# A change to a kernel

A Trainium2 kernel in Tile for eight cores. Each change is traced through the code before it is run; then its result is given, and at the end why.

## The inputs

From the reference program:

~~~python
kernel_name = 'mk_vit_tower_cls_d1_tok_img1024_r4_2f946e'
~~~

The reference program's inputs, by name, type and shape, before any split over the cores:

~~~text
x: bfloat16 [64, 3, 96, 96]
cls_tok: bfloat16 [1, 1, 256]
L0_tok_W: bfloat16 [768, 256]
L0_tok_b: bfloat16 [256]
L0_attn_norm1_w: bfloat16 [256]
L0_attn_norm1_b: bfloat16 [256]
L0_attn_wq: bfloat16 [256, 256]
L0_attn_bq: bfloat16 [256]
L0_attn_wk: bfloat16 [256, 256]
L0_attn_bk: bfloat16 [256]
L0_attn_wv: bfloat16 [256, 256]
L0_attn_bv: bfloat16 [256]
L0_attn_wg: bfloat16 [256, 256]
L0_attn_bg: bfloat16 [256]
L0_attn_wo: bfloat16 [256, 256]
L0_attn_bo: bfloat16 [256]
L0_attn_gn_w: bfloat16 [256]
L0_attn_gn_b: bfloat16 [256]
L0_attn_norm2_w: bfloat16 [256]
L0_attn_norm2_b: bfloat16 [256]
L0_attn_w_in: bfloat16 [256, 1364]
L0_attn_b_in: bfloat16 [1364]
L0_attn_w_out: bfloat16 [682, 256]
L0_attn_b_out: bfloat16 [256]
L0_ffn_gate_w: bfloat16 [64, 256]
L0_ffn_gate_bias: bfloat16 [64]
L0_ffn_eg_w: bfloat16 [64, 128, 256]
L0_ffn_eu_w: bfloat16 [64, 128, 256]
L0_ffn_ed_w: bfloat16 [64, 256, 128]
L0_ffn_sg_w: bfloat16 [256, 256]
L0_ffn_su_w: bfloat16 [256, 256]
L0_ffn_sd_w: bfloat16 [256, 256]
~~~

## The kernel

This version passes the check below. Parts that the changes do not touch are left out, as marked.

~~~python
import numpy as np
from concourse import bass, mybir
BF, F16, F32 = mybir.dt.bfloat16, mybir.dt.float16, mybir.dt.float32
ACT = mybir.ActivationFunctionType
ALU = mybir.AluOpType
AX = mybir.AxisListType
EPS = 1e-5
TILES = [(0, 111), (112, 111), (224, 74)]
FCH = [(j * 128, min(128, 682 - j * 128)) for j in range(6)]
T = 298
def input_shard_spec():
    ax = ("core_a", "core_b", "hbm")
    return {"x": (ax, None, None, None), "L0_ffn_eg_w": (ax, None, None), "L0_ffn_eu_w": (ax, None, None),
            "L0_ffn_ed_w": (ax, None, None)}
def _consts():
    import ml_dtypes
    ident = np.eye(128, dtype=np.float32)
    gamma = 1.0 - 2.0 ** (-5.0 - np.arange(16))
    tok = np.arange(111)
    img, pos = tok // 37, tok % 37
    diff = pos[None, :] - pos[:, None]
    ok = (img[None, :] == img[:, None]) & (diff >= 0)
    D = np.zeros((128, 4, 2, 2, 111), np.float32)
    for r in range(4):
        for ch in range(2):
            for par in range(2):
                h = ch * 8 + r * 2 + par
                D[:111, r, ch, par, :] = np.where(ok, 0.25 * gamma[h] ** np.maximum(diff, 0), 0.0)
    ind = np.zeros((2, 111), np.float32)
    ind[0, pos == 0] = 1.0
    ind[1, pos != 0] = 1.0
    par = np.zeros((128, 2), np.float32)
    p = np.arange(128)
    par[(p // 16) % 2 == 0, 0] = 1.0
    par[(p // 16) % 2 == 1, 1] = 1.0
    bf = ml_dtypes.bfloat16
    e64 = np.arange(64, dtype=np.float32)
    slot = e64 % 8 // 2 * 16 + e64 // 8 * 2 + e64 % 2
    lists = np.zeros((128, 130), np.float32)
    lists[:64] = np.concatenate([(slot[:, None] > slot[None, :]).astype(np.float32), np.ones((64, 64), np.float32), slot[:, None],
                                 slot[:, None]], 1)
    fl = np.zeros((128, 68), np.float32)
    fl[:64, 0:64] = e64[None, :]
    fl[:64, 64] = e64
    fl[:, 65:67] = par
    indp = np.zeros((128, 176), np.float32)
    indp[0, 112:] = slot + 1.0
    indp[:2, :111] = ind
    raw = lambda a, dt: np.ascontiguousarray(a.astype(dt)).view(np.uint16)
    blob = np.concatenate([raw(ident, bf), raw(ident, np.float16), raw(lists, bf), raw(indp, bf), raw(fl, np.float32)], 1)
    return dict(blob=blob.view(bf), D=D.reshape(128, -1).astype(np.float16))
def kernel(tc, ins, outs):
    nc = tc.nc
    out = outs[0]
    C = {k: nc.inline_tensor(v, name="cst_" + k) for k, v in _consts().items()}
    w = {k.replace("L0_attn_", "").replace("L0_ffn_", "").replace("L0_", ""): v for k, v in ins.items()}
    from contextlib import ExitStack
    ENG = mybir.EngineType
    I32 = mybir.dt.int32
    with ExitStack() as es:
        cp = es.enter_context(tc.tile_pool(name="const", bufs=1))
        sp = es.enter_context(tc.tile_pool(name="work", bufs=1))
        dp = es.enter_context(tc.tile_pool(name="dram", bufs=1, space=bass.MemoryType.DRAM))
        def load(eng, shape, src, name, dt=BF):
            t = cp.tile(shape, dt, name=name)
            eng.dma_start(out=t[:], in_=src)
            return t
        epst = cp.tile([128, 2], F32, name="epst")
        nc.vector.memset(epst[:, 0:1], EPS)
        nc.vector.memset(epst[:, 1:2], EPS * EPS)
        zero = cp.tile([128, 256], BF, name="zero")
        nc.vector.memset(zero[:], 0.0)
        xs = cp.tile([96, 3, 8, 96], BF, name="xs", tag="xs")
        xv = w["x"].rearrange("b c (g py) w -> c b g (py w)", py=8)
        blob = cp.tile([128, 698], BF, name="blob")
        tokw = cp.tile([128, 6, 256], BF, name="tokw")
        tv = w["tok_W"].rearrange("(k p) e -> p k e", p=128)
        for c in range(3):
            nc.sync.dma_start(out=xs[:, c].rearrange("p py w -> p (py w)"), in_=xv[c])
            if c == 0:
                nc.sync.dma_start(out=blob[:, 0:698], in_=C["blob"][:, :])
        nc.sync.dma_start(out=tokw[:], in_=tv)
        identb, identh = blob[:, 0:128], blob[:, 128:256].bitcast(F16)
        lists, ind = blob[0:64, 256:386], blob[0:2, 386:498]
        slotrow, iot, par = blob[0:1, 498:562], blob[0:64, 562:692].bitcast(F32), blob[:, 692:696].bitcast(F32)
        clsb = cp.tile([2, 256], BF, name="clsb")
        nc.sync.dma_start(out=clsb[0:1, :], in_=w["cls_tok"].rearrange("a b e -> (a b) e"))
        nc.sync.dma_start(out=clsb[1:2, :], in_=w["tok_b"][None, :])
        vecs = [cp.tile([32, 128], BF, name=f"vecs{a}") for a in range(2)]
        for t in vecs:
            nc.gpsimd.memset(t[:], 0.0)
        VI = {}
# ... lines 93 to 102 left out
        for k, off in (("bu", 0), ("bgg", 682)):
            nc.gpsimd.dma_start(out=vecs[1][row:row + 5, :], in_=w["b_in"][off:off + 640].rearrange("(a p) -> a p", p=128))
            nc.gpsimd.dma_start(out=vecs[1][row + 5:row + 6, 0:42], in_=w["b_in"][off + 640:off + 682][None, :])
            VI[k] = 32 + row
            row += 6
        rows = cp.tile([1, 3, 256], BF, name="rows")
        W = {}
        wen = cp.tile([128, 8, 3, 256], BF, name="wen", tag="big")
        def load_experts(a, b):
            nc.sync.dma_start(out=wen[:, a:b, 0, :], in_=w["eg_w"][a:b].rearrange("l i h -> i l h"))
            nc.sync.dma_start(out=wen[:, a:b, 1, :], in_=w["eu_w"][a:b].rearrange("l i h -> i l h"))
            nc.sync.dma_start(out=wen[:, a:b, 2, :], in_=w["ed_w"][a:b].rearrange("l (p k) i -> p l (k i)", k=2))
        W["wv"] = load(nc.sync, [128, 2, 256], w["wv"].rearrange("(k p) e -> p k e", p=128), "wv")
        load_experts(0, 2)
        for k in ["wq", "wk", "wg"]:
            W[k] = load(nc.sync, [128, 2, 256], w[k].rearrange("(k p) e -> p k e", p=128), k)
        nc.sync.dma_start(out=rows[:, 0, :], in_=w["bv"][None, :])
        load_experts(2, 4)
        Dm = load(nc.sync, [128, 4, 444], C["D"][:, :].rearrange("p (r f) -> p r f", r=4), "Dm", F16)
        load_experts(4, 8)
        W["wo"] = load(nc.sync, [128, 2, 256], w["wo"].rearrange("(k p) e -> p k e", p=128), "wo")
        nc.sync.dma_start(out=rows[:, 1, :], in_=w["bo"][None, :])
        w_in = load(nc.sync, [128, 2, 1364], w["w_in"].rearrange("(k p) e -> p k e", p=128), "w_in")
        w_out = cp.tile([128, 6, 256], BF, name="w_out")
        nc.sync.dma_start(out=w_out[:, 0:5, :], in_=w["w_out"][0:640, :].rearrange("(k p) e -> p k e", p=128))
        nc.sync.dma_start(out=w_out[0:42, 5, :], in_=w["w_out"][640:682, :])
        nc.sync.dma_start(out=rows[:, 2, :], in_=w["b_out"][None, :])
        gw = load(nc.sync, [64, 256], w["gate_w"][:, :], "gw")
        gbias = cp.tile([128, 64], BF, name="gbias")
        nc.sync.dma_start(out=gbias[:], in_=w["gate_bias"][None, :].broadcast_to([128, 64]))
        wsn = cp.tile([128, 2, 3, 256], BF, name="wsn")
        nc.sync.dma_start(out=wsn[:, :, 0, :], in_=w["sg_w"].rearrange("(c p) h -> p c h", p=128))
        nc.sync.dma_start(out=wsn[:, :, 1, :], in_=w["su_w"].rearrange("(c p) h -> p c h", p=128))
        for c in range(2):
            nc.sync.dma_start(out=wsn[:, c, 2, :].rearrange("p (k i) -> p k i", k=2),
                              in_=w["sd_w"][:, c * 128:c * 128 + 128].rearrange("(p k) i -> p k i", k=2))
        pinned = cp.tile([1, 1], F32, name="pinned")
        onesr = cp.tile([1, 128], BF, name="onesr")
        nc.gpsimd.memset(onesr[:], 1.0)
        def pin(func, dep):
            nc.scalar.activation(pinned[:], dep, func, bias=epst[0:1, 0:1], scale=0.0)
        pin(ACT.Sqrt, epst[0:1, 0:1])
        V = lambda k, j=0: vec[VI[k] // 32][:, VI[k] % 32 + j:VI[k] % 32 + j + 1]
        with tc.tile_pool(name="psA", bufs=2, space=bass.MemoryType.PSUM) as ps, \
                tc.tile_pool(name="psS", bufs=1, space=bass.MemoryType.PSUM) as psS, \
                tc.tile_pool(name="wk", bufs=2) as wk:
            def padded(name, width=T):
                t = sp.tile([128, 2, width], F16, name=name)
                nc.gpsimd.memset(t[:, :, 111:112], 0.0)
                nc.gpsimd.memset(t[:, :, 223:224], 0.0)
                return t
            pT = sp.tile([128, 6, 8, 37], BF, name="pT")
            nc.vector.memset(pT[:, :, :, 0:1], 0.0)
            xnT, x2T, xT = padded("xnT"), padded("x2T"), padded("xT")
            sTp = [cp.tile([128, 4, 462], F16, name="sT0"), sp.tile([128, 4, 462], F16, name="sT1")]
            for t in sTp:
                nc.gpsimd.memset(t[:, :, 444:462], 0.0)
            comb = sp.tile([128, 3, 64], F16, name="comb")
            nc.gpsimd.memset(comb[:], 0.0)
            onec = cp.tile([128, 1], F16, name="onec")
            nc.gpsimd.memset(onec[:], 1.0)
            lst = sp.tile([1, 72], I32, name="lst")
            nc.gpsimd.memset(lst[:], 0)
            wsT = sp.tile([128, 2, 6, 128], BF, name="wsT")
            weT = sp.tile([128, 8, 6, 128], BF, name="weT")
            wall = dp.tile([4, 8, 2, 128, 768], BF, name="wall")
            mvs = [sp.tile([128, 3, 2], F32, name=f"mv{i}") for i in range(2)]
            for t in mvs:
                nc.vector.memset(t[:], 1.0)
            vec = [None, None]
            def rsqrt(dst, src, tmp):
                nc.vector.tensor_scalar(dst.bitcast(I32), src.bitcast(I32), -0.5, float(0x5F3759DF), op0=ALU.mult, op1=ALU.add)
                for _ in range(2):
                    nc.vector.scalar_tensor_tensor(tmp, dst, -0.5, dst, op0=ALU.mult, op1=ALU.mult)
                    nc.vector.tensor_tensor(tmp, tmp, src, op=ALU.mult)
                    nc.vector.scalar_tensor_tensor(dst, tmp, 1.5, dst, op0=ALU.add, op1=ALU.mult)
            def prep_out(wp, dst, e1):
                e1(dst[:, 0:4], wp[:, 0:4])
                e1(dst[:, 4:6].rearrange("p a f -> p (a f)").rearrange("p (h k) -> p k h", k=2), wp[:, 4:6])
            def prep_in(src, tag):
                wp = (psS if tag[0] == "S" else ps).tile([128, 6, 128], BF, tag=tag, name="wp")
                sv = src.rearrange("p a f -> p (a f)")
                for b in range(6):
                    nc.tensor.transpose(wp[:, b, :], sv[:, b * 128:b * 128 + 128], identb[:])
                return wp
            def prep(src, dst, tag, e1):
                prep_out(prep_in(src, tag), dst, e1)
            ac, vc = nc.scalar.copy, nc.vector.tensor_copy
            es2 = es.enter_context(ExitStack())
            cc = es2.enter_context(tc.collective(replica_groups=[list(range(8))], shared_outs=[wall[:]], sems=1))
            (recv,) = cc.sems
            def send(pc):
                cc.remote_dma_broadcast_einops(wall[pc], weT[:, 2 * pc:2 * pc + 2].rearrange("p l a f -> p l (a f)"),
                                               remote_sem=recv, repeat="R p l f -> S R l p f")
            def tr2(z, n):
                tp = [ps.tile([128, 112], F16, tag="AB"[ch], name="p" + "AB"[ch]) for ch in range(2)]
                for ch in range(2):
                    nc.tensor.transpose(tp[ch][:, :n], z[:n, ch * 128:(ch + 1) * 128], identh[0:n, 0:n])
                return tp
            def warm(k):
                for _ in range(k):
                    nc.tensor.matmul(dummy[:], zero[:, 0:128], zero[:], start=True, stop=True)
            def warm2(k):
                for j in range(k):
                    d = ps.tile([128, 256], F32, tag="AB"[j % 2], name="p" + "AB"[j % 2])
                    nc.tensor.matmul(d[:], zero[:, 0:128], zero[:], start=True, stop=True)
            def affine(tp, n, t0, dst, kw, kb):
                nc.scalar.activation(dst[:, 0, t0:t0 + n], tp[0][:, :n], ACT.Identity, bias=V(kb, 0), scale=V(kw, 0))
                nc.vector.tensor_scalar(dst[:, 1, t0:t0 + n], tp[1][:, :n], V(kw, 1), V(kb, 1), op0=ALU.mult, op1=ALU.add)
            def vec_prep(a):
                vps = ps.tile([128, 32], BF, tag="A", name="pA")
                nc.tensor.transpose(vps[:], vecs[a][:], identb[0:32, 0:32])
                vec[a] = cp.tile([128, 32], F32, name=f"vec{a}")
                vc(vec[a][:], vps[:])
            man = es2.enter_context(tc.manual_schedule(engines={ENG.PE, ENG.DVE, ENG.Activation, ENG.Pool}))
            dummy = psS.tile([128, 256], F32, tag="S3", name="dummy")
            warm(11)
            xr = sp.tile([96, 3, 6, 8, 16], BF, name="xr")
            hp = [psS.tile([128, 256], F32, tag=f"S{i}", name=f"hp{i}") for i in range(3)]
            pv = pT[:].rearrange("p k b t -> p k (b t)")
            h = [sp.tile([128, 256], F32, name=f"h{i}") for i in range(3)]
            x0 = [sp.tile([128, 256], F32, name=f"x0{i}") for i in range(3)]
            def patch_in(c):
                vc(xr[:, c], xs[:, c].rearrange("p py (gw px) -> p gw py px", px=16))
                pp = ps.tile([128, 6, 96], BF, tag="A", name="pA")
                for g in range(6):
                    nc.tensor.transpose(pp[:, g, :], xr[:, c, g].rearrange("p py px -> p (py px)"), identb[0:96, 0:96])
                return pp
            def patch_out(c, pp):
                for half in range(2):
                    dst = pT[:, c * 2 + half, :, 1:37].rearrange("p b (gh gw) -> p gw b gh", gw=6)
                    src = pp[:].rearrange("p gw (b gh ph) -> p ph gw b gh", b=8, gh=6)[:, half]
                    (vc if c == 1 else ac)(dst, src)
            def embed(i, kc):
                t0, n = TILES[i]
                nc.tensor.matmul(hp[i][:n], pv[:, kc, i * 111:i * 111 + n], tokw[:, kc, :], start=kc == 0, stop=False)
# ... lines 239 to 249 left out
            wvc = cp.tile([128, 2, 256], F16, name="wvc")
            mwv = cp.tile([128, 32], F32, name="mwv")
            bvc = cp.tile([1, 256], F16, name="bvc")
            mbv = cp.tile([1, 16], F32, name="mbv")
# ... lines 254 to 258 left out
            rsx = [sp.tile([128, 1], F32, name=f"rsx{i}") for i in range(3)]
            mv1, zs, rz = [], [], []
            for i, (t0, n) in enumerate(TILES):
# ... lines 262 to 264 left out
                st = wk.tile([128, 6], F32, tag="st")
                mv = sp.tile([128, 2], F32, name=f"mvx{i}")
                r2 = sp.tile([128, 1], F32, name=f"rsz{i}")
# ... lines 268 to 273 left out
            def ln1z(i):
                n = TILES[i][1]
                nc.vector.reciprocal(rz[i][:n], rz[i][:n])
                z = wk.tile([128, 256], F16, tag="z", name="z")
                nc.vector.tensor_scalar(z[:n], hp[i][:n], mv1[i][:n, 0:1], rz[i][:n], op0=ALU.subtract, op1=ALU.mult)
                return tr2(z, n)
            dummy = psS.tile([128, 256], F32, tag="S3", name="dummy1")
            vec_prep(0)
            bkm = cp.tile([128, 2], F32, name="bkm")
            bkm0 = cp.tile([128, 2], F32, name="bkm0")
# ... lines 284 to 303 left out
            def x0f(i):
                n = TILES[i][1]
                nc.gpsimd.tensor_scalar(x0[i][:n], h[i][:n], mv1[i][:n, 0:1], rsx[i][:n], op0=ALU.subtract, op1=ALU.mult)
            x0f(0)
            qT = sp.tile([128, 2, T], F16, name="qT")
            kT = [sp.tile([128, 2, T], F16, name=f"kT{j}") for j in range(2)]
            gate = sp.tile([128, 2, T], F16, name="gate")
            gatew = sp.tile([128, 2, T], F16, name="gatew")
            gateb = sp.tile([128, 2, T], F16, name="gateb")
            def pr(wm, ch, tag):
                p = ps.tile([128, T], F32, tag=tag, name="p" + tag)
                for k in range(2):
                    nc.tensor.matmul(p[:], W[wm][:, k, ch * 128:ch * 128 + 128], xnT[:, k, :], start=k == 0, stop=k == 1)
                return p
            def vproj(i, tag, e):
                t0, n = TILES[i]
                vp = ps.tile([128, 256], F32, tag=tag, name="p" + tag)
                for k in range(2):
                    nc.tensor.matmul(vp[:n], xnT[:, k, t0:t0 + n], wvc[:, k, :], start=k == 0, stop=False)
                nc.tensor.matmul(vp[:n], onesr[:, :n], bvc[:], start=False, stop=True)
                v = sp.tile([128, 256], F16, name=f"v{i}")
                e(v[:n], vp[:n])
                return v
# ... lines 327 to 359 left out
            gb32 = cp.tile([128, 64], F32, name="gb32")
# ... lines 361 to 365 left out
            def scores(i, rows):
                t0, n = TILES[i]
                for r in rows:
                    t = psS.tile([128, 4, 111], F32, tag=f"S{r}", name="sps")
                    for ch in range(2):
                        for j in range(2):
                            nc.tensor.matmul(t[:n, ch * 2 + j, :n], kT[j][r * 32:r * 32 + 32, ch, t0:t0 + n],
                                             qT[r * 32:r * 32 + 32, ch, t0:t0 + n], start=True, stop=True)
                    sps[i, r] = t
            q3 = lambda a, n: a.rearrange("p (a q) -> p a q", a=4)[:, :, :n]
            def raw(i, r):
                n = TILES[i][1]
                t = wk.tile([128, 444], F16, tag="raw", name="raw")
                ac(q3(t[:n], n), sps[i, r][:n, :, :n])
                raws[i, r] = t
            def mask(i, r):
                n = TILES[i][1]
                src = q3(raws[i, r][:n], n) if r % 2 else sps[i, r][:n, :, :n]
                nc.vector.tensor_tensor(q3(sTp[i % 2][:n, r, 0:444], n), src, q3(Dm[:n, r, :], n), op=ALU.mult)
            def av(i):
                n = TILES[i][1]
                rp = rps[i] = ps.tile([128, 256], F32, tag="B", name="pB")
                for hd in range(16):
                    ch, r, j = hd // 8, (hd % 8) // 2, hd % 2
                    c0 = (ch * 2 + j) * 111
                    nc.tensor.matmul(rp[:, hd * 16:hd * 16 + 16], sTp[i % 2][:n, r, c0:c0 + 128], vs[i][:n, hd * 16:hd * 16 + 16],
                                     start=True, stop=True)
                sq = sqs[i] = wk.tile([128, 256], F32, tag="sq", name="sq")
                nc.scalar.activation(sq[:n], rp[:n], ACT.Square, scale=0.25)
            def proj0(i):
                t0, n = TILES[i]
                ap_ = aps[i] = ps.tile([128, 256], F32, tag="A", name="pA")
                for ch in range(2):
                    nc.tensor.matmul(ap_[:n], gateb[:, ch, t0:t0 + n], W["wo"][:, ch, :], start=ch == 0, stop=False)
                nc.tensor.matmul(ap_[:n], onesr[:, :n], rows[:, 1, :], start=False, stop=False)
            def red(i):
                n = TILES[i][1]
                var = vars_[i] = wk.tile([128, 16], F32, tag="var", name="var")
                nc.vector.tensor_reduce(var[:n], sqs[i][:n].rearrange("p (h d) -> p h d", d=16), AX.X, ALU.add)
                nc.scalar.activation(var[:n], var[:n], ACT.Sqrt, bias=epst[:n, 0:1])
            def gnm(i):
                n = TILES[i][1]
                var = vars_[i]
                nc.vector.reciprocal(var[:n], var[:n])
                gn = gns[i] = wk.tile([128, 256], F16, tag="z", name="gn")
                nc.vector.tensor_tensor(gn[:n].rearrange("p (h d) -> p h d", d=16), rps[i][:n].rearrange("p (h d) -> p h d", d=16),
                                        var[:n].unsqueeze(2).broadcast_to([n, 16, 16]), op=ALU.mult)
                tps[i] = tr2(gn, n)
            def mTf(i):
                t0, n = TILES[i]
                mT = wk.tile([128, 2, 111], F16, tag="mT")
                for ch in range(2):
                    nc.vector.tensor_tensor(mT[:, ch, :n], tps[i][ch][:, :n], gatew[:, ch, t0:t0 + n], op=ALU.mult)
                ap_ = aps[i]
                for ch in range(2):
                    nc.tensor.matmul(ap_[:n], mT[:, ch, :n], W["wo"][:, ch, :], start=False, stop=ch == 1)
            def ln2a(i):
                n = TILES[i][1]
                x1 = x1s[i] = wk.tile([128, 256], F32, tag="x1", name="x1")
                nc.vector.tensor_tensor(x1[:n], aps[i][:n], x0[i][:n], op=ALU.add)
                rr[i] = sp.tile([128, 256], F32, name=f"r1{i}")
                nc.gpsimd.tensor_tensor(rr[i][:n], x1[:n], h[i][:n], op=ALU.add)
                hi[i] = sp.tile([128, 256], F16, name=f"hi{i}")
                lo[i] = sp.tile([128, 256], F16, name=f"lo{i}")
                nc.gpsimd.tensor_copy(hi[i][:n], rr[i][:n])
                nc.gpsimd.tensor_tensor(lo[i][:n], rr[i][:n], hi[i][:n], op=ALU.subtract)
                st = wk.tile([128, 6], F32, tag="st")
                mv = wk.tile([128, 2], F32, tag="mv")
                rs = wk.tile([128, 1], F32, tag="rs")
# ... lines 435 to 440 left out
            def ln2z(i, mv, rs):
                t0, n = TILES[i]
                rq = wk.tile([128, 1], F32, tag="rq", name="rq")
                nc.vector.reciprocal(rq[:n], rs[:n])
                z = wk.tile([128, 256], F16, tag="z2", name="z2")
                if i == 2:
                    nc.vector.tensor_scalar(z[:n], x1s[i][:n], mv[:n, 0:1], rq[:n], op0=ALU.subtract, op1=ALU.mult)
                else:
                    nm = wk.tile([128, 1], F32, tag="nm")
                    nc.vector.scalar_tensor_tensor(nm[:n], mv[:n, 0:1], -1.0, rq[:n], op0=ALU.mult, op1=ALU.mult)
                    nc.scalar.activation(z[:n], x1s[i][:n], ACT.Identity, bias=nm[:n], scale=rq[:n])
                return z
            def ln2t(i, z):
                tps[i] = tr2(z, TILES[i][1])
            def ln2c(i):
                t0, n = TILES[i]
                affine(tps[i], n, t0, x2T, "norm2_w", "norm2_b")
# ... lines 458 to 513 left out
            yp = [psS.tile([128, 256], F32, tag=f"S{i}", name=f"y{i}") for i in range(3)]
            def res(i):
                t0, n = TILES[i]
                nc.tensor.matmul(yp[i][:n], onesr[:, :n], rows[:, 2, :], start=True, stop=False, skip_group_check=True)
                for part in (hi, lo):
                    nc.tensor.matmul(yp[i][:n], identh[0:n, 0:n], part[i][:n], start=False, stop=False, skip_group_check=True)
# ... lines 520 to 530 left out
            gT = cp.tile([128, 2, 64], BF, name="gT")
            def ffn_down(j, f):
                fn = FCH[j][1]
                for i, (t0, n) in enumerate(TILES):
                    nc.tensor.matmul(yp[i][:n], f[:fn, t0:t0 + n], w_out[:fn, j, :], start=False, stop=j == 5, skip_group_check=True)
            fl = None
            for j, (f0, fn) in enumerate(FCH):
                up = ps.tile([128, T], F32, tag="A", name="pA")
                gp = ps.tile([128, T], F32, tag="B", name="pB")
                for k in range(2):
                    nc.tensor.matmul(up[:fn], w_in[:, k, f0:f0 + fn], x2T[:, k, :], start=k == 0, stop=k == 1)
                for k in range(2):
                    nc.tensor.matmul(gp[:fn], w_in[:, k, 682 + f0:682 + f0 + fn], x2T[:, k, :], start=k == 0, stop=k == 1)
                s = wk.tile([128, T], F16, tag="s")
                nc.scalar.activation(s[:fn], up[:fn], ACT.Silu, bias=V("bu", j)[:fn])
                f = wk.tile([128, T], F16, tag="f")
                nc.vector.scalar_tensor_tensor(f[:fn], gp[:fn], V("bgg", j)[:fn], s[:fn], op0=ALU.add, op1=ALU.mult)
                if j > 0:
                    ffn_down(j - 1, fl)
                if j == 1:
                    gps = psS.tile([128, 2, 64], BF, tag="S3", name="gps")
                    for ch in range(2):
                        nc.tensor.transpose(gps[:, ch, :], gw[:, ch * 128:(ch + 1) * 128], identb[0:64, 0:64])
                    vc(gT[:], gps[:])
                if j == 5:
                    pin(ACT.Sqrt, s[0:1, 0:1])
                fl = f
            ffn_down(5, fl)
            lp = psS.tile([128, 3, 64], F32, tag="S3", name="lp")
            nc.vector.memset(lp[:], 0.0)
            mv3 = [sp.tile([128, 2], F32, name=f"mvy{i}") for i in range(3)]
            rs3 = [sp.tile([128, 1], F32, name=f"rsy{i}") for i in range(3)]
            def ln3s(i):
                n = TILES[i][1]
                st = wk.tile([128, 6], F32, tag="st", name="st")
                nc.vector.bn_stats(st[:n], yp[i][:n])
                nc.vector.bn_aggr(mv3[i][:n], st[:n])
                nc.scalar.activation(rs3[i][:n], mv3[i][:n, 1:2], ACT.Sqrt, bias=epst[:n, 0:1])
            def ln3z(i):
                n = TILES[i][1]
                rq = wk.tile([128, 1], F32, tag="rq", name="rq")
                nc.vector.reciprocal(rq[:n], rs3[i][:n])
                z = wk.tile([128, 256], F16, tag="z", name="z")
                if i > 0:
                    nc.vector.tensor_scalar(z[:n], yp[i][:n], mv3[i][:n, 0:1], rq[:n], op0=ALU.subtract, op1=ALU.mult)
                else:
                    nm = wk.tile([128, 1], F32, tag="nm", name="nm")
                    nc.vector.scalar_tensor_tensor(nm[:n], mv3[i][:n, 0:1], -1.0, rq[:n], op0=ALU.mult, op1=ALU.mult)
                    nc.scalar.activation(z[:n], yp[i][:n], ACT.Identity, bias=nm[:n], scale=rq[:n])
                return z
            def ln3t(i, tp):
                t0, n = TILES[i]
                for ch in range(2):
                    vc(xT[:, ch, t0:t0 + n], tp[ch][:, :n])
                for ch in range(2):
                    nc.tensor.matmul(lp[:n, i, :], xT[:, ch, t0:t0 + n], gT[:, ch, :], start=ch == 0, stop=ch == 1)
            sc = sp.tile([128, 3, 64], F32, name="sc")
            gs = sp.tile([128, 3, 8], F32, name="gs")
            m8 = sp.tile([128, 3, 8], F32, name="m8")
            t8 = sp.tile([128, 3, 8], F32, name="t8")
            cw = sp.tile([128, 3, 64], F16, name="cw")
            e8 = lambda a: a.rearrange("p (g e) -> p g e", e=8)
            def route(i):
                nc.vector.scalar_tensor_tensor(sc[:, i], sc[:, i], 0.5, gb32[:], op0=ALU.mult, op1=ALU.add)
                nc.vector.tensor_reduce(gs[:, i], e8(sc[:, i]), AX.X, ALU.max)
            def route2(i):
                nc.vector.scalar_tensor_tensor(e8(sc[:, i]), gs[:, i].unsqueeze(2).broadcast_to([128, 8, 8]), m8[:, i, 3:4], e8(sc[:, i]),
                                               op0=ALU.is_ge, op1=ALU.mult)
            def tanh(i):
                nc.scalar.activation(sc[:, i], lp[:, i], ACT.Tanh, scale=0.5)
            def gu(wg):
                gp = ps.tile([128, T], F32, tag="A", name="pA")
                up = ps.tile([128, T], F32, tag="B", name="pB")
                for k in range(2):
                    nc.tensor.matmul(gp[:], wg(k), xT[:, k, 0:T], start=k == 0, stop=k == 1)
                for k in range(2):
                    nc.tensor.matmul(up[:], wg(2 + k), xT[:, k, 0:T], start=k == 0, stop=k == 1)
                s = wk.tile([128, T], F16, tag="s", name="s")
                nc.scalar.activation(s[:], gp[:], ACT.Silu)
                return s, up
            def down(m, wd, last=False):
                for i, (t0, n) in enumerate(TILES):
                    nc.tensor.matmul(yp[i][:n], m[:, t0:t0 + n], wd, start=False, stop=last, skip_group_check=True)
            def mx(i):
                nc.vector.max(m8[:, i], gs[:, i])
            def top(i):
                nc.vector.max(t8[:, i], sc[:, i])
            def sel(i):
                nc.vector.tensor_scalar(cw[:, i], sc[:, i], t8[:, i, 5:6], None, op0=ALU.is_ge)
# ... lines 620 to 636 left out
            for c in range(2):
                s, up = gu(lambda b, c=c: wsT[:, c, b, :])
                upc = wk.tile([128, T], F32, tag="upc", name="upc")
                ac(upc[:], up[:])
                m = wk.tile([128, T], F16, tag="ms", name="ms")
                nc.gpsimd.tensor_tensor(m[:], upc[:], s[:], op=ALU.mult)
                ms.append(m)
            def shared(c):
                down(ms[c], wsT[:, c, 4:6, :].rearrange("p a f -> p (a f)"))
# ... lines 646 to 658 left out
            sm = sp.tile([128, 3], F32, name="sm")
            nc.vector.tensor_reduce(sm[:, 0:2], t8[:, 0:2, 0:6], AX.X, ALU.add)
            sel(2)
            nc.vector.tensor_reduce(sm[:, 2:3], t8[:, 2, 0:6], AX.X, ALU.add)
            dummy = psS.tile([128, 256], F32, tag="S3", name="dummy4")
            warm(2)
            cnt = psS.tile([64, 68], F32, tag="S3", name="cnt")
            for i, (t0, n) in enumerate(TILES):
                nc.tensor.matmul(cnt[0:1, 0:64], onec[:n], cw[:n, i, :], start=i == 0, stop=i == 2)
            for i, (t0, n) in enumerate(TILES):
                nc.tensor.matmul(cnt[:, 64:65], cw[:n, i, :], onec[:n], start=i == 0, stop=i == 2)
            nc.vector.tensor_scalar(sm[:], sm[:], 1e-8, None, op0=ALU.add)
            rowv = sp.tile([1, 64], F32, name="rowv")
            top8 = sp.tile([1, 8], F32, name="top8")
            lstA = sp.tile([1, 8], I32, name="lstA")
            used = sp.tile([64, 1], BF, name="used")
            usedf = sp.tile([64, 1], F32, name="usedf")
            nc.vector.scalar_tensor_tensor(rowv[:], cnt[0:1, 0:64], 0.0, slotrow, op0=ALU.is_gt, op1=ALU.mult)
            nc.vector.tensor_scalar(used[:], cnt[:, 64:65], 0.0, None, op0=ALU.is_gt)
            nc.vector.max(top8[:], rowv[:])
            vc(usedf[:], used[:])
            nc.vector.tensor_scalar(lstA[:], top8[:], -1.0, 0.0, op0=ALU.add, op1=ALU.max)
            cq = psS.tile([64, 4], F32, tag="S3", name="cq")
            nc.tensor.matmul(cq[:, 0:1], lists[:, 0:64], used[:], start=True, stop=True)
            nc.tensor.matmul(cq[:, 1:2], lists[:, 64:128], used[:], start=True, stop=True)
            shared(0)
            warm2(2)
            nc.vector.reciprocal(sm[:], sm[:])
            t4 = sp.tile([64, 2], F32, name="t4")
            vc(t4[:], cq[:, 0:2])
            def combf(i):
                nc.vector.scalar_tensor_tensor(comb[:, i], cw[:, i], sm[:, i:i + 1], sc[:, i], op0=ALU.mult, op1=ALU.mult)
            oneh = sp.tile([64, 64], F16, name="oneh")
            combf(0)
            nc.vector.tensor_scalar(oneh[:], iot[:, 0:64], t4[:, 0:1], usedf[:], op0=ALU.is_equal, op1=ALU.mult)
            vc(lst[:, 0:1], t4[0:1, 1:2])
            combf(1)
            combf(2)
            lp_ = psS.tile([1, 64], F32, tag="S3", name="lp_")
            nc.tensor.matmul(lp_[:], lists[:, 128:129], oneh[:], start=True, stop=True)
            vc(lst[:, 4:68], lp_[:])
            shared(1)
            ctp = psS.tile([64, T], F16, tag="S3", name="ctp")
            for i, (t0, n) in enumerate(TILES):
                m = min(112, T - t0)
                nc.tensor.transpose(ctp[:, t0:t0 + m], comb[:m, i, :], identh[0:m, 0:m])
            combT = sp.tile([64, T], F16, name="combT")
            ac(combT[:], ctp[:])
            warm2(4)
            NS, NB = 12, 6
            cbs = [sp.tile([128, T], F16, name=f"cb{j}") for j in range(NS + NB)]
            cbk = lambda k: cbs[NS + k] if k < NB else cbs[k % NS]
            combS = sp.tile([64, T], F16, name="combS")
            combD = dp.tile([64, T], F16, name="combD")
            def cb_pe(k, e):
                cbp = ps.tile([128, T], F32, tag="AB"[k % 2], name="p" + "AB"[k % 2])
                nc.tensor.matmul(cbp[:], oneh[:, k:k + 1].broadcast_to([64, 128]), combT[:], start=True, stop=True)
                e(cbk(k)[:], cbp[:])
            cb_pe(0, vc)
            cb_pe(1, ac)
            csp = psS.tile([64, T], F32, tag="S3", name="csp")
            nc.tensor.matmul(csp[:], oneh[:], combT[:], start=True, stop=True)
            ac(combS[:], csp[:])
            for k in range(2, NB):
                cb_pe(k, ac if k % 2 else vc)
            cc.wait_inc(recv, 64, acquire=[wall[:]])
            mm = [sp.tile([128, T], F16, name=f"mm{j}") for j in range(4)]
            wsl = [sp.tile([128, 768], BF, name=f"wsl{j}") for j in range(NS)]
            wflat = wall[:].rearrange("c r l p f -> (c r l) p f")
            why = "the list holds numbers of experts, 0 to 63, and their count is 1 to 64"
            SP = [ENG.SP]
            total = nc.values_load(lst[0:1, 0:1], min_val=1, max_val=64, skip_runtime_bounds_check_because=why)
            def chunk(c, ids):
                if c % 2 == 0:
                    src = lstA[0:1, 2 * c:2 * c + 4] if c < 4 else lst[0:1, 4 + 2 * c:8 + 2 * c]
                    _, ids = nc.values_load_multi_w_load_instructions(src, engines=SP, min_val=0, max_val=63,
                                                                      skip_runtime_bounds_check_because=why)
                for k in (2 * c, 2 * c + 1):
                    nc.sync.dma_start(out=wsl[k % NS][:], in_=wflat[bass.ds(ids[k % 4], 1)].rearrange("e p f -> (e p) f"))
                for k in (2 * c, 2 * c + 1):
                    if k >= NB:
                        nc.sync.dma_start(out=cbk(k)[:], in_=combD[k:k + 1, :].broadcast_to([128, T]))
                for k in (2 * c, 2 * c + 1):
                    s, up = gu(lambda b: wsl[k % NS][:, b * 128:b * 128 + 128])
                    if k == 0:
                        nc.scalar.dma_start(out=combD[:], in_=combS[:])
                    uc = wk.tile([128, T], F16, tag="uc", name="uc")
                    nc.vector.tensor_tensor(uc[:], s[:], cbk(k)[:], op=ALU.mult)
                    if k >= 2:
                        down(mm[(k - 2) % 4], wsl[(k - 2) % NS][:, 512:768])
                    nc.vector.tensor_tensor(mm[k % 4][:], up[:], uc[:], op=ALU.mult)
                return ids
            def nest(c, ids):
                ids = chunk(c, ids)
                def end():
                    for k in (2 * c, 2 * c + 1):
                        down(mm[k % 4], wsl[k % NS][:, 512:768], last=k % 2 == 1)
                    for i, (t0, n) in enumerate(TILES):
                        (ac if i == 1 else vc)(fin[i][:n], yp[i][:n])
                if c == 31:
                    end()
                    return
                with tc.If(total <= 2 * (c + 1)) as cmp:
                    end()
                with cmp.Else():
                    nest(c + 1, ids)
            fin = [sp.tile([128, 256], BF, name=f"fin{i}") for i in range(3)]
            nest(0, None)
            es2.close()
        every = [cp.tile([128, 8, 256], BF, name=f"every{i}") for i in range(3)]
        ov = out.rearrange("(r i) n d -> (i n) r d", r=8)
        with tc.collective(replica_groups=[list(range(8))], shared_outs=[e[:] for e in every], sems=3) as c2:
            for i, (t0, n) in enumerate(TILES):
                c2.remote_dma_broadcast_einops(every[i][:n], fin[i][:n], remote_sem=c2.sems[i], repeat="R p f -> S p R f")
            for i, (t0, n) in enumerate(TILES):
                c2.wait_inc(c2.sems[i], 16, acquire=[every[i][:n]])
        for i, (t0, n) in enumerate(TILES):
            (nc.sync, nc.scalar, nc.sync)[i].dma_start(out=ov[i * 111:i * 111 + n], in_=every[i][:n])
~~~

## The check

Each version is built for the chip and then run in the instruction-level simulator with its race detector on. The run must end, and the outputs must be finite and agree with the reference within bounds. A version can fail by a data race, a semaphore race, a deadlock, NaN or inf, wrong values, a read of memory that it has not written, or a refusal by the build. The simulator fills memory that was never written with NaN and refuses most reads of bytes that still belong to an earlier tile. Tile gives a tile its slot at its first write; tiles of one tag take their slots in the order in which the code first writes them, while other ready work may be reordered; a deadlock over slots is found when the kernel is built. The race detector takes semaphore waits and drains, with what follows from them, as order. Queue order serves between TensorE's matmuls and transposes, except in the row-tile case below; on another engine it does not order a compute instruction's write after an earlier compute instruction's read, whatever the distance. It also counts as data races, when nothing orders them, two engines on one PSUM bank and 32-partition quadrant, reads included; two matmuls from different row tiles of one tiling mode into one bank and quadrant; and two Pool instructions in which different Q7 cores both read or both write the same 16 partitions, the cores being counted from each operand's start partition. A wait on an engine's compute instruction covers its earlier compute instructions. Most reads of SBUF or PSUM bytes last written under another tensor's name are refused, padding included.

## Change 1, to the kernel above

~~~diff
--- before.py
+++ after.py
@@ -44,11 +44,14 @@
     fl[:64, 64] = e64
     fl[:, 65:67] = par
     indp = np.zeros((128, 176), np.float32)
-    indp[0, 112:] = slot + 1.0
+    indp[0, 112:] = slot
     indp[:2, :111] = ind
+    tri = np.zeros((128, 160), np.float32)
+    tri[:, :128] = p[:, None] < p[None, :]
+    tri[:, 128:] = np.arange(1, 33)
     raw = lambda a, dt: np.ascontiguousarray(a.astype(dt)).view(np.uint16)
     blob = np.concatenate([raw(ident, bf), raw(ident, np.float16), raw(lists, bf), raw(indp, bf), raw(fl, np.float32)], 1)
-    return dict(blob=blob.view(bf), D=D.reshape(128, -1).astype(np.float16))
+    return dict(blob=blob.view(bf), D=D.reshape(128, -1).astype(np.float16), tri=tri.astype(np.float16))
 def kernel(tc, ins, outs):
     nc = tc.nc
     out = outs[0]
@@ -136,6 +139,7 @@
         for c in range(2):
             nc.sync.dma_start(out=wsn[:, c, 2, :].rearrange("p (k i) -> p k i", k=2),
                               in_=w["sd_w"][:, c * 128:c * 128 + 128].rearrange("(p k) i -> p k i", k=2))
+        tri = load(nc.sync, [128, 160], C["tri"][:, :], "tri", F16)
         pinned = cp.tile([1, 1], F32, name="pinned")
         onesr = cp.tile([1, 128], BF, name="onesr")
         nc.gpsimd.memset(onesr[:], 1.0)
@@ -161,6 +165,12 @@
             nc.gpsimd.memset(comb[:], 0.0)
             onec = cp.tile([128, 1], F16, name="onec")
             nc.gpsimd.memset(onec[:], 1.0)
+            c64 = cp.tile([128, 64], F16, name="c64")
+            nc.gpsimd.memset(c64[:], 64.0)
+            ones64 = cp.tile([64, 64], BF, name="ones64")
+            nc.gpsimd.memset(ones64[:], 1.0)
+            combT = sp.tile([64, 336], F16, name="combT")
+            nc.gpsimd.memset(combT[:, T:], 0.0)
             lst = sp.tile([1, 72], I32, name="lst")
             nc.gpsimd.memset(lst[:], 0)
             wsT = sp.tile([128, 2, 6, 128], BF, name="wsT")
@@ -566,11 +576,12 @@
                 nc.vector.bn_stats(st[:n], yp[i][:n])
                 nc.vector.bn_aggr(mv3[i][:n], st[:n])
                 nc.scalar.activation(rs3[i][:n], mv3[i][:n, 1:2], ACT.Sqrt, bias=epst[:n, 0:1])
+            zt = [None] * 3
             def ln3z(i):
                 n = TILES[i][1]
                 rq = wk.tile([128, 1], F32, tag="rq", name="rq")
                 nc.vector.reciprocal(rq[:n], rs3[i][:n])
-                z = wk.tile([128, 256], F16, tag="z", name="z")
+                z = zt[i] = sp.tile([128, 256], F16, name=f"zt{i}")
                 if i > 0:
                     nc.vector.tensor_scalar(z[:n], yp[i][:n], mv3[i][:n, 0:1], rq[:n], op0=ALU.subtract, op1=ALU.mult)
                 else:
@@ -662,48 +673,62 @@
             nc.vector.tensor_reduce(sm[:, 2:3], t8[:, 2, 0:6], AX.X, ALU.add)
             dummy = psS.tile([128, 256], F32, tag="S3", name="dummy4")
             warm(2)
-            cnt = psS.tile([64, 68], F32, tag="S3", name="cnt")
+            vk = psS.tile([64, 68], F32, tag="S3", name="vk")
+            nc.tensor.matmul(vk[:, 0:64], onesr[:, 0:64], slotrow, start=True, stop=False)
             for i, (t0, n) in enumerate(TILES):
-                nc.tensor.matmul(cnt[0:1, 0:64], onec[:n], cw[:n, i, :], start=i == 0, stop=i == 2)
+                nc.tensor.matmul(vk[:, 0:64], c64[:n], cw[:n, i, :], start=False, stop=i == 2)
+            nc.tensor.matmul(vk[:, 64:65], slotrow, onesr[:, 0:1], start=True, stop=False)
             for i, (t0, n) in enumerate(TILES):
-                nc.tensor.matmul(cnt[:, 64:65], cw[:n, i, :], onec[:n], start=i == 0, stop=i == 2)
+                nc.tensor.matmul(vk[:, 64:65], cw[:n, i, :], c64[:n, 0:1], start=False, stop=i == 2)
             nc.vector.tensor_scalar(sm[:], sm[:], 1e-8, None, op0=ALU.add)
-            rowv = sp.tile([1, 64], F32, name="rowv")
             top8 = sp.tile([1, 8], F32, name="top8")
+            topi = sp.tile([1, 8], I32, name="topi")
             lstA = sp.tile([1, 8], I32, name="lstA")
-            used = sp.tile([64, 1], BF, name="used")
-            usedf = sp.tile([64, 1], F32, name="usedf")
-            nc.vector.scalar_tensor_tensor(rowv[:], cnt[0:1, 0:64], 0.0, slotrow, op0=ALU.is_gt, op1=ALU.mult)
-            nc.vector.tensor_scalar(used[:], cnt[:, 64:65], 0.0, None, op0=ALU.is_gt)
-            nc.vector.max(top8[:], rowv[:])
-            vc(usedf[:], used[:])
-            nc.vector.tensor_scalar(lstA[:], top8[:], -1.0, 0.0, op0=ALU.add, op1=ALU.max)
+            lstR = sp.tile([1, 8], I32, name="lstR")
+            vcol = sp.tile([64, 1], F32, name="vcol")
+            urf = sp.tile([64, 2], F32, name="urf")
+            ur = sp.tile([64, 2], BF, name="ur")
+            rank = sp.tile([64, 1], F32, name="rank")
+            gtm = sp.tile([64, 64], F32, name="gtm")
+            nc.vector.max(top8[:], vk[0:1, 0:64])
+            vc(vcol[:], vk[:, 64:65])
+            vc(topi[:], top8[:])
+            nc.vector.tensor_scalar(urf[:, 0:1], vcol[:], 64.0, None, op0=ALU.is_ge)
+            nc.vector.tensor_scalar(lstA[:], topi[:], 63, None, op0=ALU.bitwise_and)
+            nc.vector.scalar_tensor_tensor(urf[:, 1:2], vcol[:], 64.0 * 33, urf[:, 0:1], op0=ALU.is_lt, op1=ALU.mult)
+            nc.vector.scalar_tensor_tensor(gtm[:], vk[:, 0:64], vcol[:], ones64[:], op0=ALU.is_gt, op1=ALU.mult, accum_out=rank[:])
+            vc(ur[:], urf[:])
             cq = psS.tile([64, 4], F32, tag="S3", name="cq")
-            nc.tensor.matmul(cq[:, 0:1], lists[:, 0:64], used[:], start=True, stop=True)
-            nc.tensor.matmul(cq[:, 1:2], lists[:, 64:128], used[:], start=True, stop=True)
+            nc.tensor.matmul(cq[:, 0:2], lists[:, 64:128], ur[:], start=True, stop=True)
             shared(0)
             warm2(2)
+            oneh = sp.tile([64, 72], F16, name="oneh")
             nc.vector.reciprocal(sm[:], sm[:])
-            t4 = sp.tile([64, 2], F32, name="t4")
-            vc(t4[:], cq[:, 0:2])
+            t4 = sp.tile([64, 4], F32, name="t4")
+            nc.vector.tensor_scalar(t4[:, 0:1], cq[:, 0:1], -1.0, None, op0=ALU.add)
+            nc.vector.tensor_scalar(t4[:, 1:2], cq[:, 1:2], -1.0, -8.0, op0=ALU.mult, op1=ALU.max)
+            oneh8 = sp.tile([64, 8], F16, name="oneh8")
+            nc.vector.tensor_scalar(oneh8[:], iot[:, 0:8], rank[:], t4[:, 0:1], op0=ALU.add, op1=ALU.is_equal)
             def combf(i):
                 nc.vector.scalar_tensor_tensor(comb[:, i], cw[:, i], sm[:, i:i + 1], sc[:, i], op0=ALU.mult, op1=ALU.mult)
-            oneh = sp.tile([64, 64], F16, name="oneh")
+            nc.vector.scalar_tensor_tensor(t4[:, 2:3], t4[:, 0:1], 1.0, t4[:, 1:2], op0=ALU.add, op1=ALU.add)
+            nc.vector.tensor_scalar(oneh[:, 64:72], oneh8[:], urf[:, 1:2], None, op0=ALU.mult)
+            nc.vector.tensor_scalar(t4[:, 3:4], rank[:], t4[:, 2:3], None, op0=ALU.is_lt)
+            vc(lst[:, 0:1], t4[0:1, 2:3])
+            nc.vector.tensor_scalar(oneh[:, 0:64], iot[:, 0:64], rank[:], t4[:, 3:4], op0=ALU.is_equal, op1=ALU.mult)
             combf(0)
-            nc.vector.tensor_scalar(oneh[:], iot[:, 0:64], t4[:, 0:1], usedf[:], op0=ALU.is_equal, op1=ALU.mult)
-            vc(lst[:, 0:1], t4[0:1, 1:2])
             combf(1)
+            lp_ = psS.tile([1, 72], F32, tag="S3", name="lp_")
+            nc.tensor.matmul(lp_[:], lists[:, 128:129], oneh[:], start=True, stop=True)
+            vc(lstR[:], lp_[:, 64:72])
+            vc(lst[:, 4:68], lp_[:, 0:64])
             combf(2)
-            lp_ = psS.tile([1, 64], F32, tag="S3", name="lp_")
-            nc.tensor.matmul(lp_[:], lists[:, 128:129], oneh[:], start=True, stop=True)
-            vc(lst[:, 4:68], lp_[:])
             shared(1)
             ctp = psS.tile([64, T], F16, tag="S3", name="ctp")
             for i, (t0, n) in enumerate(TILES):
                 m = min(112, T - t0)
                 nc.tensor.transpose(ctp[:, t0:t0 + m], comb[:m, i, :], identh[0:m, 0:m])
-            combT = sp.tile([64, T], F16, name="combT")
-            ac(combT[:], ctp[:])
+            ac(combT[:, 0:T], ctp[:])
             warm2(4)
             NS, NB = 12, 6
             cbs = [sp.tile([128, T], F16, name=f"cb{j}") for j in range(NS + NB)]
@@ -712,22 +737,95 @@
             combD = dp.tile([64, T], F16, name="combD")
             def cb_pe(k, e):
                 cbp = ps.tile([128, T], F32, tag="AB"[k % 2], name="p" + "AB"[k % 2])
-                nc.tensor.matmul(cbp[:], oneh[:, k:k + 1].broadcast_to([64, 128]), combT[:], start=True, stop=True)
+                nc.tensor.matmul(cbp[:], oneh[:, k:k + 1].broadcast_to([64, 128]), combT[:, 0:T], start=True, stop=True)
                 e(cbk(k)[:], cbp[:])
-            cb_pe(0, vc)
+            clp = psS.tile([111, 3, 8], F32, tag="S3", name="clp")
+            for i, (t0, n) in enumerate(TILES):
+                nc.tensor.matmul(clp[:, i, :], combT[:, t0:t0 + 111], oneh[:, 64:72], start=True, stop=True)
+            c8 = sp.tile([111, 3, 8], F16, name="c8")
+            sel8 = sp.tile([111, 3, 8], F16, name="sel8")
+            nc.vector.tensor_scalar(sel8[:], clp[:], 0.0, None, op0=ALU.not_equal)
+            vc(c8[:], clp[:])
+            cb_pe(0, ac)
             cb_pe(1, ac)
-            csp = psS.tile([64, T], F32, tag="S3", name="csp")
-            nc.tensor.matmul(csp[:], oneh[:], combT[:], start=True, stop=True)
-            ac(combS[:], csp[:])
-            for k in range(2, NB):
-                cb_pe(k, ac if k % 2 else vc)
+            rl8 = sp.tile([111, 3, 8], F16, name="rl8")
+            P = [sp.tile([111, 8, 32], F16, name=f"P{i}") for i in range(3)]
+            Pw = [sp.tile([111, 8, 32], F16, name=f"Pw{i}") for i in range(3)]
+            wide = lambda a: a.unsqueeze(2).broadcast_to([111, 8, 32])
+            cols = lambda a, g: a[:, 4 * g:4 * g + 4, :].rearrange("p e c -> p (e c)")
+            xgs = [sp.tile([128, 2, 128], F16, name=f"xgs{g}") for g in range(2)]
+            wts = [sp.tile([128, 3, 111], F16, name=f"wts{g}") for g in range(2)]
+            mgs = [sp.tile([128, 128], F16, name=f"mgs{g}") for g in range(2)]
+            ogs = [sp.tile([128, 256], F16, name=f"ogs{g}") for g in range(2)]
+            rw = [sp.tile([128, 768], BF, name=f"rw{j}") for j in range(8)]
+            def picks():
+                rk8 = psS.tile([111, 3, 8], F32, tag="S3", name="rk8")
+                for i in range(3):
+                    for j in range(i):
+                        nc.tensor.matmul(rk8[:, i, :], onec[0:111].broadcast_to([111, 111]), sel8[:, j, :], start=j == 0, stop=False)
+                    nc.tensor.matmul(rk8[:, i, :], tri[0:111, 0:111], sel8[:, i, :], start=i == 0, stop=True)
+                nc.vector.scalar_tensor_tensor(rl8[:], rk8[:], 1.0, sel8[:], op0=ALU.add, op1=ALU.mult)
+                for i in range(3):
+                    nc.vector.tensor_tensor(P[i][:], wide(rl8[:, i, :]), tri[0:111, 128:160].unsqueeze(1).broadcast_to([111, 8, 32]),
+                                            op=ALU.is_equal)
+                csp = psS.tile([64, T], F32, tag="S3", name="csp")
+                nc.tensor.matmul(csp[:], oneh[:, 0:64], combT[:, 0:T], start=True, stop=True)
+                ac(combS[:], csp[:])
+            def gather(g):
+                xg = ps.tile([128, 2, 128], F32, tag="AB"[g], name="p" + "AB"[g])
+                for hf in range(2):
+                    for i, (t0, n) in enumerate(TILES):
+                        nc.tensor.matmul(xg[:, hf, :], zt[i][:n, hf * 128:hf * 128 + 128], cols(P[i][:n], g), start=i == 0, stop=i == 2)
+                ac(xgs[g][:], xg[:])
+            def weigh():
+                for i in range(3):
+                    nc.vector.tensor_tensor(Pw[i][:], P[i][:], wide(c8[:, i, :]), op=ALU.mult)
+            def turn(g):
+                wp = ps.tile([128, 3, 112], F16, tag="AB"[g], name="p" + "AB"[g])
+                for i in range(3):
+                    nc.tensor.transpose(wp[:, i, 0:111], cols(Pw[i], g), identh[0:111, 0:111])
+                ac(wts[g][:], wp[:, :, 0:111])
+            def pgu(g):
+                gp = ps.tile([128, 128], F32, tag="A", name="pA")
+                up = ps.tile([128, 128], F32, tag="B", name="pB")
+                for o, b0 in ((gp, 0), (up, 2)):
+                    for j in range(4):
+                        for k in range(2):
+                            nc.tensor.matmul(o[:, 32 * j:32 * j + 32], rw[4 * g + j][:, (b0 + k) * 128:(b0 + k) * 128 + 128],
+                                             xgs[g][:, k, 32 * j:32 * j + 32], start=k == 0, stop=k == 1)
+                s = wk.tile([128, 128], F16, tag="sg", name="sg")
+                nc.scalar.activation(s[:], gp[:], ACT.Silu)
+                nc.vector.tensor_tensor(mgs[g][:], up[:], s[:], op=ALU.mult)
+            def pdown(g):
+                op = ps.tile([128, 256], F32, tag="AB"[g], name="p" + "AB"[g])
+                for j in range(4):
+                    nc.tensor.matmul(op[32 * j:32 * j + 32, :], mgs[g][:, 32 * j:32 * j + 32], rw[4 * g + j][:, 512:768], start=True, stop=True)
+                ac(ogs[g][:], op[:])
+            def scatter(g):
+                for i, (t0, n) in enumerate(TILES):
+                    nc.tensor.matmul(yp[i][:n], wts[g][:, i, :n], ogs[g][:], start=False, stop=False, skip_group_check=True)
+            stages = {1: [picks],
+                      2: [lambda: gather(0), weigh, lambda: gather(1), lambda: cb_pe(2, ac), lambda: cb_pe(3, ac), lambda: turn(0), lambda: pgu(0)],
+                      3: [lambda: pdown(0), lambda: cb_pe(4, ac), lambda: cb_pe(5, ac)],
+                      4: [lambda: scatter(0), lambda: turn(1), lambda: pgu(1)],
+                      5: [lambda: pdown(1)],
+                      6: [lambda: scatter(1)]}
+            def run(a, b):
+                for k in range(a, b):
+                    for f in stages.get(k, []):
+                        f()
             cc.wait_inc(recv, 64, acquire=[wall[:]])
             mm = [sp.tile([128, T], F16, name=f"mm{j}") for j in range(4)]
             wsl = [sp.tile([128, 768], BF, name=f"wsl{j}") for j in range(NS)]
             wflat = wall[:].rearrange("c r l p f -> (c r l) p f")
             why = "the list holds numbers of experts, 0 to 63, and their count is 1 to 64"
             SP = [ENG.SP]
-            total = nc.values_load(lst[0:1, 0:1], min_val=1, max_val=64, skip_runtime_bounds_check_because=why)
+            total = nc.values_load(lst[0:1, 0:1], min_val=0, max_val=64, skip_runtime_bounds_check_because=why)
+            def rare(q):
+                _, ids = nc.values_load_multi_w_load_instructions(lstR[0:1, 4 * q:4 * q + 4], engines=SP, min_val=0, max_val=63,
+                                                                  skip_runtime_bounds_check_because=why)
+                for j in range(4):
+                    nc.sync.dma_start(out=rw[4 * q + j][:], in_=wflat[bass.ds(ids[j], 1)].rearrange("e p f -> (e p) f"))
             def chunk(c, ids):
                 if c % 2 == 0:
                     src = lstA[0:1, 2 * c:2 * c + 4] if c < 4 else lst[0:1, 4 + 2 * c:8 + 2 * c]
@@ -738,7 +836,10 @@
                 for k in (2 * c, 2 * c + 1):
                     if k >= NB:
                         nc.sync.dma_start(out=cbk(k)[:], in_=combD[k:k + 1, :].broadcast_to([128, T]))
+                if c < 2:
+                    rare(c)
                 for k in (2 * c, 2 * c + 1):
+                    run(k, k + 1)
                     s, up = gu(lambda b: wsl[k % NS][:, b * 128:b * 128 + 128])
                     if k == 0:
                         nc.scalar.dma_start(out=combD[:], in_=combS[:])
@@ -751,6 +852,9 @@
             def nest(c, ids):
                 ids = chunk(c, ids)
                 def end():
+                    if c == 0:
+                        rare(1)
+                    run(2 * c + 2, 7)
                     for k in (2 * c, 2 * c + 1):
                         down(mm[k % 4], wsl[k % NS][:, 512:768], last=k % 2 == 1)
                     for i, (t0, n) in enumerate(TILES):
~~~

### Trace

1. The hunks, in order:
- `_consts`: `indp` row 0 loses its `+ 1.0`; new fp16 `tri` [128,160] holds a strict triangle and the row 1..32.
- Loads: `tri` goes to SBUF on the sync queue.
- Memsets: new `c64`, `ones64`, `combT` [64,336] (columns 298 on zeroed).
- `ln3z`: `z` becomes a lasting `zt{i}` in place of tag "z".
- Routing: `vk` replaces `cnt` in S3; `rank`, `urf`, `ur`, `topi`, `lstR`, `gtm` are new; `oneh` widens to [64,72]; `lp_` to [1,72].
- `cb_pe` and after: `clp`, `rk8` in S3; the `csp` block moves into `picks`; gather, weigh, turn, pgu, pdown and scatter are queued in `stages`.
- `chunk`, `nest`: `rare(c)`, `run(k, k + 1)`, and `run(2 * c + 2, 7)` in `end`; `total` gets min_val 0.

2. Is `vk` numerically right? `onesr[:, 0:64]` against `slotrow` puts slot in every row, then `c64` against `cw` adds 64·count. The largest value is 64·298+63 = 19135, exact in fp32. The second group starts with `slotrow` as stationary operand, giving slot by partition in column 64. Its start flag clears written-bits of the bank, not data (the Trainium skill's PSUM page), and the first group is already stopped. Closed by `stop=i == 2`.

3. Do the ranks agree with the lists? All 64 values differ because slots differ. `vcol` is compared with `vk[:, 0:64]`, and the sum of `is_gt` is meant as `rank`; that the accumulator adds is taken from its use. `topi & 63` restores the slot of the top eight. With U used experts and R of count at most 32 (V < 2112), `cq` gives U and R; `t4` holds U-1, -min(R,8), then N = U-min(R,8), then rank < N. For U=20, R=5: N=15, and columns 64..68 of `oneh` mark ranks 19..15, the rest being zero through `urf[:, 1:2]`. If N=0, chunk 0 still runs with columns 0..63 of `oneh` zero, so it contributes nothing. The partition of experts is consistent.

4. Who writes `combT` before `clp` reads it? Columns 0..297 come from `ac(combT[:, 0:T], ctp[:])`; 298..335 from the memset. The three reads are 0..110, 112..222 and 224..334, all inside 336, and they skip the padding columns 111 and 223. `ctp` itself is covered by widths 112, 112, 74. Closed by `nc.gpsimd.memset(combT[:, T:], 0.0)`.

5. Is `rk8` summed properly? For i=0 only `tri`, start True. For i=1, j=0 starts and `tri` continues. For i=2, j=0 starts, j=1 and `tri` continue. `tri[p, m]` is 1 for p<m and multiplies `sel8`, so the result is the number of earlier tokens that picked the expert. `rl8` runs 1..count, count ≤ 32 for a rare expert, matching `tri[..., 128:160]`. The gather uses `zt[i][:n]` and `P[i][:n]`, and n ≤ 111, so no unwritten row enters.

6. Where does the moved `csp` block now stand against its reader? The removed lines were
`nc.tensor.matmul(csp[:], oneh[:], combT[:], ...)` and `ac(combS[:], csp[:])`, placed before `nest(0, None)`. The only writer of `combS` now is `ac(combS[:], csp[:])` inside `picks`. The reader is unchanged:
`if k == 0: nc.scalar.dma_start(out=combD[:], in_=combS[:])`.
By hand for `chunk(0, None)`: the ids are loaded, `wsl[0]`, `wsl[1]` are fetched, `rare(0)` is issued.
- k=0: `run(0, 1)` looks up `stages.get(0, [])`. The keys are 1 to 6, so the list is empty. `gu` follows, then the DMA from `combS`.
- k=1: `run(1, 2)` calls `picks`, and only here is `combS` written.
So in program order the read comes before the first write of the tile. Can another path write it first? `combS` is created by `sp.tile([64, T], F16, name="combS")` in unchanged code and no memset names it. Could scheduling turn it round? ACT is among the engines of `tc.manual_schedule`, and a dependency tracker that follows program order would make the later write wait for the earlier read, not the reverse. The read of unwritten bytes is met on every schedule.

7. Does its effect depend on data? The DMA stands outside any `tc.If`: `chunk(0, ...)` runs before the first `If`, so it always executes. The stale rows would be used for k ≥ `NB` = 6 through `combD[k:k + 1, :]`, but the read itself happens first, of memory holding NaN or, in a reused slot, another tile's bytes. A read before a tile has a slot might also be refused by the builder; the printed lines do not decide that.

8. The remaining places. `pdown` writes `op[32 * j:32 * j + 32, :]` with K=128: column tiles 0, 32, 64, 96, all in distinct quadrants, with full row span, so no pair of row tiles shares a bank and quadrant. 256 fp32 is 1 KiB of a 2 KiB bank. In `turn`'s `wp`, transposes are fp16 with 111 columns in a 112-wide slot; slot starts are 224 bytes apart, and an odd last element zeroes only the pad half-word. The copy takes `[:, :, 0:111]`, closing it.

9. `end` at c=0: `rare(1)` then `run(2, 7)` does stages 2 to 6; at c=1 it runs 4 to 6, the earlier ones having been run by `run(2, 3)`, `run(3, 4)`. For c=3, `run(8, 7)` is empty and stage 6 came at k=6. Every path calls each stage once, and `scatter` uses start False before the closing `down(..., last=...)`. `cbk(2)`..`cbk(5)` are written in stages 2 and 3: k=2 and k=3 in stage 2, k=4 and k=5 in stage 3, each before use.

10. Weighing. Routing arithmetic, padding columns and PSUM use close on printed lines. One fault is certain: `combS` is read by the DMA at k=0 while its only writer is in stage 1. No value compared later is reached sooner than that read. The forecast is a failure by reading unwritten memory, with a build refusal as the lesser alternative.

Verdict before the run: it reads memory that it has not written, or goes out of bounds (chance of passing: 4 in 100).

### Result

The version read memory that it had not written, or went out of bounds.

~~~text
concourse.bass_interp.WorkerFailure: Worker process crashed during simulation: 3 (exit code 1), 4 (exit code 1), 7 (exit code 1), 8 (exit code 1)
Worker 3 raised RuntimeError: Attempt to read data for sbuf tensor combS_1128 (id: 204) accessed memory that's uninitialized
(The other workers' errors are in this exception's `raised`, and on stderr.)
~~~

## Trying a fix

Step 6 found it: worker 3's refused read of `combS_1128` is the `combD` DMA at k=0, one stage before `picks` writes `combS` at k=1. The repair can place that read after stage 1; moving it to k=1 keeps the change's delayed `csp` block.

~~~diff
--- before.py
+++ after.py
@@ -842,5 +842,5 @@
                     run(k, k + 1)
                     s, up = gu(lambda b: wsl[k % NS][:, b * 128:b * 128 + 128])
-                    if k == 0:
+                    if k == 1:
                         nc.scalar.dma_start(out=combD[:], in_=combS[:])
                     uc = wk.tile([128, T], F16, tag="uc", name="uc")
~~~

At k=1 `run(1, 2)` has called `picks`, so all 64 rows and `T` columns of `combS` are written before the DMA, which Tile makes wait for the copy. Chunk 0 always runs both passes, and `combD` is first read at k=6, so no reader is overtaken. No tile is added. The remaining risk is a second fault in the gather, scatter or `rare` stages inside the arms, which the first stop hid. Chance of passing: 82 in 100.

The patched version passed the check.

The pass confirms that the read of `combS` was the whole of what the check refused, in the simulator only, since the patched version was not run on a chip. The patch cures the fault: the DMA now depends on the copy in `picks`. It issues the store to `combD` one pass later, at k=1 of chunk 0, and keeps the rest of the change. The DMA line could instead close `picks`, after `ac(combS[:], csp[:])` (not run).

## Why change 1 failed

The deciding rule is the checker's: a `dma_start`'s read of SBUF bytes that nothing has written is refused. In the passing kernel the same DMA line was protected by the `csp` block, which stood before `nest(0, None)`.

A chip would be harmed too. By the code, `combD` would receive whatever bytes lie in `combS` and is never sent again, so experts from `k` = 6 on would be weighted with garbage whenever the list reaches that far (not run).

The trace in hindsight. The forecast was right. Steps 6 and 7 decided it and hold. The run also settles step 7's open doubt whether the builder would refuse first: it did not, since simulation began.

Step 2 is false in one figure. The `TILES` hold 111+111+74 = 296 tokens, since two of the `T` = 298 columns are padding, so the largest value that `vk` can hold is 64·296+63 = 19007. The trace took 298 for the number of tokens and gave 19135, which is only an upper bound; its conclusion, that the sums are exact in fp32, stands.

Step 3 took the accumulator's addition from its use, as it said. The trace named no second fault, and the patched version's pass showed none.

To carry over. When a tile's only write is moved into a staged callback, run the first trip of the loop by hand and check that the stage comes before each unchanged reader of that tile.
